# Giving every padding slot its own row of the scattered expert-output tensor, and the Vector engine's destination arithmetic for it

A Trainium2 kernel in raw Bass, reviewed for correctness before it was run.

## The reference

~~~python
import numpy as np
import jax
import jax.numpy as jnp
def _softmax(x, axis=-1):
    return jax.nn.softmax(x, axis=axis)
def _gelu(x):
    return jax.nn.gelu(x, approximate=True)
def _silu(x):
    return jax.nn.silu(x)
def _sigmoid(x):
    return jax.nn.sigmoid(x)
def _layernorm(x, axis=-1, eps=1e-05):
    m = jnp.mean(x, axis=axis, keepdims=True)
    v = jnp.var(x, axis=axis, keepdims=True)
    return (x - m) / jnp.sqrt(v + eps)
def _scatter_add(tgt, idx, src, axis=0):
    return tgt.at[idx].add(src)
def _segment_sum(src, seg, n):
    return jax.ops.segment_sum(src, seg, n)
kernel_name = 'mk_adaln_ffn_d1_seqx_r4_062ded'
def setup_inputs(seed: int=0):
    np.random.seed(seed)
    _w = jnp.asarray
    def _rec_inputs():
        import jax
        import jax.numpy as jnp
        _rk = jax.random.key(seed)
        x = -0.0002071 + 1 * jax.random.normal(jax.random.fold_in(_rk, 1), (64, 64, 256), jnp.float32)
        _lenS = 64 - jax.random.randint(jax.random.fold_in(_rk, 7), (64,), 0, max(1, 64 // 4) + 1, jnp.int32)
        _lenS2 = 64 - jax.random.randint(jax.random.fold_in(_rk, 8), (64,), 0, max(1, 64 // 4) + 1, jnp.int32)
        cond_8 = jax.random.uniform(jax.random.fold_in(_rk, 11), (64, 8), jnp.float32, 0.0, 0.983423)
        return (x, cond_8)
    x, cond_8 = _rec_inputs()
    def _L0_cond_setup():
        import jax, jax.numpy as jnp
        import numpy as np
        R = 16
        ALPHA = 32.0
        SCALING = ALPHA / R
        key = jax.random.key(seed)
        ks = jax.random.split(key, 6)
        B, T, C, O, E = (16, 375, 256, 256, 8)
        x = jax.random.normal(ks[0], (B, T, C), dtype=jnp.float32)
        w = jax.random.uniform(ks[1], (B, E), dtype=jnp.float32)
        W_base = jax.random.normal(ks[2], (O, C), dtype=jnp.float32) * 0.02
        b_base = jax.random.normal(ks[3], (O,), dtype=jnp.float32) * 0.02
        As = jax.random.normal(ks[4], (E, R, C), dtype=jnp.float32) * 0.02
        Bs = jax.random.normal(ks[5], (E, O, R), dtype=jnp.float32) * 0.02
        return {'x': x, 'w': w, 'W_base': W_base, 'b_base': b_base, 'As': As, 'Bs': Bs}
    _L0_cond_all = _L0_cond_setup()
    _L0_cond_in = {k: v for k, v in _L0_cond_all.items() if k in ('W_base', 'b_base', 'As', 'Bs')}
    del _L0_cond_all
    def _L0_ffn_setup():
        import jax, jax.numpy as jnp
        import numpy as np
        B, S, D = (1, 512, 256)
        E, K, F = (8, 2, 352)
        NS = 2
        SCALE = 2.5
        def _swiglu_mlp(x, wg, wu, wd):
            return jax.nn.silu(x @ wg) * (x @ wu) @ wd
        key = jax.random.key(seed)
        ks = jax.random.split(key, 8)
        s = 0.02
        return {'hidden_states': jax.random.normal(ks[0], (B, S, D), jnp.float32), 'gate_w': jax.random.normal(ks[1], (E, D), jnp.float32) * s, 'w_gate': jax.random.normal(ks[2], (E, D, F), jnp.float32) * s, 'w_up': jax.random.normal(ks[3], (E, D, F), jnp.float32) * s, 'w_down': jax.random.normal(ks[4], (E, F, D), jnp.float32) * s, 'sw_gate': jax.random.normal(ks[5], (D, F * NS), jnp.float32) * s, 'sw_up': jax.random.normal(ks[6], (D, F * NS), jnp.float32) * s, 'sw_down': jax.random.normal(ks[7], (F * NS, D), jnp.float32) * s}
    _L0_ffn_all = _L0_ffn_setup()
    _L0_ffn_in = {k: v for k, v in _L0_ffn_all.items() if k in ('gate_w', 'w_gate', 'w_up', 'w_down', 'sw_gate', 'sw_up', 'sw_down')}
    del _L0_ffn_all
    return {'x': x, 'cond_8': cond_8, 'L0_cond_W_base': _L0_cond_in['W_base'], 'L0_cond_b_base': _L0_cond_in['b_base'], 'L0_cond_As': _L0_cond_in['As'], 'L0_cond_Bs': _L0_cond_in['Bs'], 'L0_ffn_gate_w': _L0_ffn_in['gate_w'], 'L0_ffn_w_gate': _L0_ffn_in['w_gate'], 'L0_ffn_w_up': _L0_ffn_in['w_up'], 'L0_ffn_w_down': _L0_ffn_in['w_down'], 'L0_ffn_sw_gate': _L0_ffn_in['sw_gate'], 'L0_ffn_sw_up': _L0_ffn_in['sw_up'], 'L0_ffn_sw_down': _L0_ffn_in['sw_down']}
def reference(x, cond_8, L0_cond_W_base, L0_cond_b_base, L0_cond_As, L0_cond_Bs, L0_ffn_gate_w, L0_ffn_w_gate, L0_ffn_w_up, L0_ffn_w_down, L0_ffn_sw_gate, L0_ffn_sw_up, L0_ffn_sw_down):
    import jax
    import jax.numpy as jnp
    def _L0_cond_ref(x, w, W_base, b_base, As, Bs):
        import jax, jax.numpy as jnp
        import numpy as np
        R = 16
        ALPHA = 32.0
        SCALING = ALPHA / R
        out = jnp.einsum('btc,oc->bto', x, W_base) + b_base
        h = jnp.einsum('btc,erc->bter', x, As)
        lora = jnp.einsum('bter,eor,be->bto', h, Bs, w)
        return out + lora * SCALING
    def _L0_ffn_ref(hidden_states, gate_w, w_gate, w_up, w_down, sw_gate, sw_up, sw_down):
        import jax, jax.numpy as jnp
        import numpy as np
        B, S, D = (1, 512, 256)
        E, K, F = (8, 2, 352)
        NS = 2
        SCALE = 2.5
        def _swiglu_mlp(x, wg, wu, wd):
            return jax.nn.silu(x @ wg) * (x @ wu) @ wd
        identity = hidden_states
        x = hidden_states.reshape(-1, hidden_states.shape[-1])
        T = x.shape[0]
        logits = x.astype(jnp.float32) @ gate_w.astype(jnp.float32).T
        scores = jax.nn.softmax(logits, axis=-1)
        topk_w, topk_i = jax.lax.top_k(scores, K)
        topk_w = topk_w / (topk_w.sum(-1, keepdims=True) + 1e-20) * SCALE
        combine = jnp.zeros((T, E), jnp.float32).at[jnp.arange(T)[:, None], topk_i].set(topk_w)
        g = jax.nn.silu(jnp.einsum('td,edf->etf', x, w_gate)) * jnp.einsum('td,edf->etf', x, w_up)
        expert_out = jnp.einsum('etf,efd->etd', g, w_down)
        y = jnp.einsum('te,etd->td', combine, expert_out).astype(x.dtype)
        y = y.reshape(identity.shape)
        return y + _swiglu_mlp(identity, sw_gate, sw_up, sw_down)
    x = x + _L0_ffn_ref(_L0_cond_ref(x, cond_8, L0_cond_W_base, L0_cond_b_base, L0_cond_As, L0_cond_Bs), L0_ffn_gate_w, L0_ffn_w_gate, L0_ffn_w_up, L0_ffn_w_down, L0_ffn_sw_gate, L0_ffn_sw_up, L0_ffn_sw_down)
    return x
_drawn_inputs = setup_inputs
def setup_inputs(seed=0):
    import zlib
    import numpy as np
    out = dict(_drawn_inputs(seed))
    spreads = {}
    factors = {}
    for name, (base, spread) in spreads.items():
        noise = np.random.default_rng([zlib.crc32(name.encode()), seed]).standard_normal(out[name].shape)
        drawn = base * np.exp(spread * noise) if base else spread * noise
        out[name] = jnp.asarray(drawn.astype(out[name].dtype))
    for name, factor in factors.items():
        out[name] = (out[name] * factor).astype(out[name].dtype)
    return out
~~~

## The kernel before

This version failed with a data race:

~~~text
RaceCondition: Single-core race (core 0)
WRITE(y_rows) without proper synchronization with prior op WRITE(y_rows) that updates s_sc2 to 272, but this WRITE only waited on s_sc2 >= 256. Both are SDMA packets (numbered per (queue, engine) ring, over the whole run, in the order their producers registered them): prior is packet #137 on SWDGE queue 0 (qPoolDynamic) engine 10; current is packet #138 on SWDGE queue 0 (qPoolDynamic) engine 10: same ring (engine 10), but no packet from #137 up to (not including) #138 carries DMB or WB, and a bit on the later packet itself orders nothing before it. Remedy: DMB or WB on the earlier packet (or o [cut]
Prior Instruction I-1183 :  PL DMACopy out=[dt.float32@y_rows_set:[[256, 8320], [1, 256]]] in=[dt.float32@y_sb_set+512:[[1024, 128], [1, 256]], dt.int32@dst_i_set+66:[[71, 128], [1, 1]], R[Pool_last_index_1181]] queue=qPoolDynamic mode=Copy oob_is_err=True cce_op=AluOpType.bypass single_packet=False ant_dge_precooked=False  update:S[s_sc2]+=16
Current Instruction I-1189 :  PL DMACopy out=[dt.float32@y_rows_set:[[256, 8320], [1, 256]]] in=[dt.float32@y_sb_set+768:[[1024, 128], [1, 256]], dt.int32@dst_i_set+67:[[71, 128], [1, 1]], R[Pool_last_index_1187]] queue=qPoolDynamic mode=Copy oob_is_err=True cce_op=AluOpType.bypass single_packet=False ant_dge_precooked=False  update:S[s_sc3]+=16
~~~

Parts that the change does not touch are left out, as marked.

~~~python
from contextlib import ExitStack
import concourse.bass as bass
from concourse import mybir
F32 = mybir.dt.float32
F32R = mybir.dt.float32r
BF16 = mybir.dt.bfloat16
F16 = mybir.dt.float16
U16 = mybir.dt.uint16
I32 = mybir.dt.int32
ALU = mybir.AluOpType
ACT = mybir.ActivationFunctionType
AX = mybir.AxisListType
P = 128
TOPK = 2
LORA_SCALING = 2.0
ROUTED_SCALE = 2.5
def adaln_moe(nc, x, cond, w_base, b_base, lora_a, lora_b, gate_w, w_gate, w_up, w_down,
              sw_gate, sw_up, sw_down, out):
    NB, SEQ, D = x.shape
    E, RANK, _ = lora_a.shape
    F = w_gate.shape[2]
    FS = sw_gate.shape[1]
    T = NB * SEQ
    NT = T // P
    K = D // P
    ER = E * RANK
    DX = D + E
    FULL = F // P
    REST = F - FULL * P
    FC = FULL + 1
    NBLK = (TOPK * T + E * (P - 1)) // P
    NBLKP = NBLK + NBLK % 2
    GT = 512
    TG = GT // P
    NG = T // GT
    GB = GT // SEQ
    SFULL = FS // P
    HALF = FS - SFULL * P
    NC = SFULL + 1
    SW = 2 * FS
    NPG = 5
    NPRE = NPG * NC
    UE = NPRE
    UP = NPRE + NBLK
    TURN = 12
    WARM = 14
    RANK_AT = 5
    PADS = NBLK - TOPK * T // P
    ROW = 2 * D + 16
    assert K == 2 and ER == P and E == 8 and HALF == 64 and GT % SEQ == 0 and NG == 8 and NC == 6
    x_rows = x.rearrange("b s d -> (b s) d")
    out_rows = out.rearrange("b s d -> (b s) d")
    x1_dram = nc.dram_tensor("x1_halves", (T, 2 * D), U16, kind="Internal").ap()
    base_dram = nc.dram_tensor("base_rows", (NPG * GT, D), F32, kind="Internal").ap()
    slot_dram = nc.dram_tensor("slot_rows", (NBLK * P, ROW), U16, kind="Internal").ap()
    y_dram = nc.dram_tensor("y_rows", (TOPK * T + P, D), F32, kind="Internal").ap()
    with ExitStack() as ctx:
        def sb(name, shape, dt=F32, where=ctx):
            return where.enter_context(nc.sbuf_tensor(name, shape, dt))
        def sem(name):
            return ctx.enter_context(nc.semaphore(name))
        bank = [ctx.enter_context(nc.psum_tensor(f"bank{i}", [P, 512], F32)) for i in range(8)]
        ident = sb("ident", [P, P])
        spare = sb("spare", [1, 4])
        top_w = [sb(f"top_w{c}", [P, NT]) for c in range(TOPK)]
        dst_i = sb("dst_i", [P, NBLK], I32)
        came = sb("came", [P, NBLK, 2], U16)
        pad_i = sb("pad_i", [P, PADS], I32)
        blk_e = sb("blk_e", [1, NBLKP], I32)
        sg_h = sb("sg_h", [P, K, SW], F32R)
        sd_h = sb("sd_h", [P, NC, D], F32R)
        with ExitStack() as own:
            sg_own = sb("sg_own", [P, K, SW], F32, own)
            sd_own = sb("sd_own", [P, NC, D], F32, own)
        sg_l = sb("sg_l", [P, K, SW], F32R)
        sd_l = sb("sd_l", [P, NC, D], F32R)
        xs_h = [sb("xs_h1", [P, K, GT], F32R)]
        with ExitStack() as own:
            xs_w = [sb("xs_w1", [P, K, GT], F32, own)]
        xs_l = [sb("xs_l1", [P, K, GT], F32R)]
        raw = sb("raw", [P, 2 * K, GT], U16)
        with ExitStack() as proj:
            xt_h = [sb(f"xt_h{i}", [P, K, GT], F32R, proj) for i in range(2)]
            xt_l = [sb(f"xt_l{i}", [P, K, GT], F32R, proj) for i in range(2)]
            x1_half = [sb(f"x1_half{i}", [P, TG, 2 * D], U16, proj) for i in range(2)]
        gt_h = [sb(f"gt_h{i}", [P, GT], F32R) for i in range(2)]
        gt_l = [sb(f"gt_l{i}", [P, GT], F32R) for i in range(2)]
        with ExitStack() as own:
            sb("act_of_block", [P, F], F32, own)
            g = sb("g", [P, F], F32, own)
            empty = sb("empty", [P, ROW], U16, own)
            assert F * 4 + ROW <= 4 * GT
        act = sb("act", [P, GT])
        with ExitStack() as own:
            marks = sb("marks", [P, NT, 2], U16, own)
            slot_i = sb("slot_i", [P, TOPK, NT], I32, own)
            top_v = [sb(f"top_v{c}", [P, NT], F32, own) for c in range(TOPK)]
            red_w = sb("red_w", [P, NT], F32, own)
            stage = [sb(f"stage{i}", [P, TG, ROW], U16, own) for i in range(2)]
        assert NT * 6 + TG * ROW <= GT + 8 * D
        sb("act_end", [P, GT])
        turned = [sb(f"turned{i}", [P, 2 * K, P], U16) for i in range(4)]
        rt_h = [sb(f"rt_h{i}", [P, D], F32R) for i in range(2)]
        with ExitStack() as own:
            rt_w = [sb(f"rt_w{i}", [P, D], F32, own) for i in range(2)]
        rt_l = [sb(f"rt_l{i}", [P, D], F32R) for i in range(2)]
        y_sb = sb("y_sb", [P, TG, D])
        GU, DN = K * 2 * F, FC * D
        REC = GU + DN
        HI, LO = 0, E * REC
        PAD = NT // 2
# ... lines 112 to 145 left out
        red, ee, bend, bbase, tokens_to, pad_cmp, pads_f, slot_f, blk_cmp, blk_ef = inside("g", LO + 7 * REC, [
            ("red", [P, NT], F32), ("ee", [P, E, E], F32), ("bend", [P, E], F32), ("bbase", [P, E], F32),
            ("tokens_to", [P, E], F32), ("pad_cmp", [P, PADS, E], F32), ("pads_f", [P, PADS], F32),
            ("slot_f", [P, TOPK, NT], F32), ("blk_cmp", [1, NBLKP, E], BF16), ("blk_ef", [1, NBLKP], F32)])
        with ExitStack() as own:
            raw_p = sb("raw_p", [P, 2 * K, GT], U16, own)
# ... lines 152 to 155 left out
            acc = [sb(f"acc{j}", [P, TG, D], F32, own) for j in range(NG)]
            pick = [[sb(f"pick{c}_{j}", [P, TG, D], F32, own) for j in range(NG)] for c in range(TOPK)]
        assert K * GT * 3 + NG * 3 * TG * D <= 2 * E * REC
        w_all = sb("w_all", [P, 2, E, REC], F32R)
# ... lines 160 to 183 left out
        s_pad = [sem(f"s_pad{i}") for i in range(PADS)]
        s_came, s_dst, s_ids = sem("s_came"), sem("s_dst"), sem("s_ids")
        s_turn = [sem(f"s_turn{i}") for i in range(4)]
        s_xslv = sem("s_xslv")
# ... lines 188 to 193 left out
        TX, MAIN, HB = bank[0:2], [bank[2], bank[3], bank[4], bank[6]], bank[5]
        G_B, U_B, Y_B = [bank[0], bank[2]], [bank[1], bank[3]], bank[4:6]
        RANK_B = bank[6]
        NB_AT = (NT + 1) * E
        PC_AT = NB_AT + E
        IOTA_AT = PC_AT + E
        assert IOTA_AT + NBLKP <= 512
        EG, EU, TB, YE = bank[0], bank[1], bank[2], bank[6:8]
# ... lines 202 to 224 left out
        N_SPART = 6
# ... lines 226 to 229 left out
        N_PART = 4
        BY_V = (2, 3, 4)
        TURN_OF = [0, 1, 2, 3, 4, 5, 7, 6]
        def all_put(n):
            return s_put[n % 4], 16 * TOPK * TG * (n // 4 + 1)
        STORE_AT = (2, 5, 7)
        @block.sync
        def _(sp):
# ... lines 238 to 342 left out
            store_base(NPG - 1)
            for i in range(4, NBLK):
                turn_rows(i)
            def load_sums(j):
                start = base_dram if j < NPG else x_rows
                sp.dma_start(acc[j][:], start[j * GT:(j + 1) * GT, :].rearrange("(t p) d -> p t d", p=P)).then_inc(s_acc[j], 16)
                for c in range(TOPK):
                    r = c * T + j * GT
                    sp.dma_start(pick[c][j][:], y_dram[r:r + GT, :].rearrange("(t p) d -> p t d", p=P)).then_inc(s_acc[j], 16)
            def store_own(j):
                for h in range(2):
# ... lines 354 to 357 left out
            def store_early(j):
                sp.wait_ge(s_emix, TOPK * TG * (j + 1))
                sp.dma_start(out_rows[j * GT:(j + 1) * GT, :].rearrange("(t p) d -> p t d", p=P), acc[j][:]).then_inc(s_out, 16)
            sp.wait_ge(s_D, UP)
            sp.wait_ge(s_base, 16 * NPG)
            load_raw(NPG + 1, raw_p)
            for i in range(4):
                sp.wait_ge(s_sc[i], 16 * ((NBLK - i + 3) // 4))
            load_sums(NPG)
            load_sums(0)
# ... lines 368 to 381 left out
            last = NG - 1
            for n, (first, end) in ((0, (0, 2)), (2, (3, 4))):
                sp.wait_ge(s_fin, 2 * last + n + 1)
                r = last * GT
                sp.dma_start(out_rows[r + first * P:r + end * P, :].rearrange("(t p) d -> p t d", p=P),
                             acc[last][:, first:end, :]).then_inc(s_out, 16)
            sp.wait_ge(s_out, 16 * (2 * (NG - NPG) + 1 + NPG))
        @block.gpsimd
        def _(pool):
# ... lines 391 to 395 left out
            def before_dma():
                pool.wait_ge(s_pool, n_pool[0])
                n_pool[0] += 1
                pool.tensor_tensor(spare[0:1, 1:2], spare[0:1, 0:1], spare[0:1, 0:1], ALU.add).then_inc(s_pool, 1)
            pool.memset(spare[:], 0.0)
            link(pool.memset(ident[:], 1.0))
            pool.affine_select(out=ident[:], in_=ident[:], compare_op=ALU.is_equal, fill=0.0, base=0,
                               pattern=[[-1, P]], channel_multiplier=1).then_inc(s_ident, 1)
            small = dict(allow_small_or_imprecise_dtypes=True)
            pool.iota(down_e[:], pattern=[[-1, E]], base=E, channel_multiplier=0, **small)
            pool.iota(step128[:], pattern=[[P, NT]], base=0, channel_multiplier=0, **small)
            pool.iota(iota_pad[:], pattern=[[P, PADS]], base=0, channel_multiplier=1, **small)
            pool.iota(dst_i[:], pattern=[[P, NBLK]], base=0, channel_multiplier=1)
            pool.iota(iota_blk[:], pattern=[[1, NBLKP]], base=0, channel_multiplier=0, **small)
            pool.memset(ones[:], 1.0)
            link(pool.memset(tri[:], 1.0))
            link(pool.affine_select(out=tri[:], in_=tri[:], compare_op=ALU.is_gt, fill=0.0, base=0,
                                    pattern=[[1, P]], channel_multiplier=-1))
            link(pool.memset(upto[:], 1.0))
            link(pool.affine_select(out=upto[:], in_=upto[:], compare_op=ALU.is_ge, fill=0.0, base=0,
                                    pattern=[[1, E], [-1, E]], channel_multiplier=0))
            for buf in upto_tile:
                pool.memset(buf[:, 0:PAD, :], 0.0)
            pool.memset(mark[:, 0:PAD, :], 0.0)
            pool.memset(mark[:, PAD + NT, :], 0.0).then_inc(s_const, 1)
            pool.wait_ge(s_const, 1)
            def shared_low(i):
                own_ap, hi, lo = shared_part(i)
                pool.wait_ge(s_shi, i + 1)
                pool.tensor_tensor(lo, own_ap, hi.bitcast(F32), ALU.subtract).then_inc(s_slo, 1)
            def routed_low(e):
                for i in range(N_PART):
                    own_ap, hi, lo = routed_part(e, i)
                    pool.wait_ge(s_whi, TURN_OF[e] * N_PART + i + 1)
                    pool.tensor_tensor(lo, own_ap, hi.bitcast(F32), ALU.subtract).then_inc(s_wlo, 1)
            def split_low(j):
                b = xs_of(j)
                for k in range(K):
                    pool.wait_ge(s_xsh, 2 * j + k + 1)
                    pool.tensor_tensor(xs_l[b][:, k, :], xs_w[b][:, k, :], xs_h[b][:, k, :].bitcast(F32),
                                       ALU.subtract).then_inc(s_xsl, 1)
            def into_slots(rows, where, done):
                pool.indirect_dma_start(slot_dram, bass.IndirectOffsetOnAxis(ap=where, axis=0), rows, None).then_inc(done, 16)
            for i in range(N_SPART):
                shared_low(i)
            split_low(0)
            routed_low(0)
            pool.wait_ge(s_x1, NT)
            link(pool.iota(slot_i[:, 0, :], pattern=[[P, NT]], base=0, channel_multiplier=1))
            pool.tensor_copy(marks[:, :, 0], slot_i[:, 0, :]).then_inc(s_ids, 1)
            split_low(1)
            pool.wait_ge(s_mark, 1)
            src, d, step = mark, 1, 0
            while d < NT:
                dst = upto_tile[step % 2]
                link(pool.tensor_tensor(dst[:, PAD:PAD + NT, :], src[:, PAD:PAD + NT, :],
                                        src[:, PAD - d:PAD + NT - d, :], ALU.add))
                src, d, step = dst, 2 * d, step + 1
            assert d == 2 * PAD and src is upto_tile[(step - 1) % 2]
            pool.tensor_copy(spare[0:1, 3:4], spare[0:1, 0:1]).then_inc(s_sums, 1)
            for i in range(2):
                pool.wait_ge(s_x1st[i], 16 * (NG // 2))
            for b in range(2):
                ins = pool.memset(stage[b][:, :, 2 * D + 2:ROW], 0)
            link(ins)
            pool.wait_ge(s_slot_i, 1)
            for n in range(NG):
                b = n % 2
                pool.wait_ge(s_stage[b], 16 * (n // 2 + 1))
                link(pool.tensor_copy(stage[b][:, :, 2 * D:2 * D + 2], marks[:, n * TG:(n + 1) * TG, :]))
                for r in range(TG):
                    t = n * TG + r
                    for c in range(TOPK):
                        into_slots(stage[b][:, r, :], slot_i[:, c, t:t + 1], s_put[n % 4])
                    if (n, r) == (NG - 1, 1):
                        pool.wait_ge(*all_put(n - 1))
                        pool.wait_ge(s_top_w, 1)
                        link(pool.memset(empty[:].bitcast(F32), 0.0))
                        link(pool.iota(empty[:, 2 * D:2 * D + 2].bitcast(I32), pattern=[[0, 1]], base=T - 2 ** 16,
                                       channel_multiplier=1))
            pool.wait_ge(s_pad_i, 1)
            for n in range(PADS):
                into_slots(empty[:], pad_i[:, n:n + 1], s_pad[n])
            pool.wait_ge(s_dst, 1)
            def scatter(i):
                pool.wait_ge(s_y, i + 1)
                before_dma()
                pool.indirect_dma_start(y_dram, bass.IndirectOffsetOnAxis(ap=dst_i[:, i:i + 1], axis=0),
                                        y_sb[:, i % 4, :], None).then_inc(s_sc[i % 4], 16)
            for i in range(NBLK):
                if i == 14:
                    split_low(NPG)
                scatter(i)
            for j in range(NPG + 1, NG):
                split_low(j)
        @block.tensor
        def _(pe):
            def turn_x(i):
                pe.wait_ge(s_xin[i % 2], 16 * (i // 2 + 1))
                if i >= 1:
                    pe.wait_ge(s_txl, 2 * i)
                for k in range(K):
                    for t in range(TG):
                        mm = pe.transpose(TX[k][:, t * P:(t + 1) * P], xin[i % 2][:, t, k * P:(k + 1) * P], ident[:])
                    mm.then_inc(s_tx, 1)
            def lora_in(i):
                h, lo = xt_h[i % 2], xt_l[i % 2]
                for k in range(K):
                    pe.wait_ge(s_txh, 2 * i + k + 1)
                    pe.matmul(HB[:, 0:GT], at_h[:, k, :], h[:, k, :], start=(k == 0), stop=False)
                    pe.matmul(HB[:, 0:GT], at_l[:, k, :], h[:, k, :], start=False, stop=False)
                for k in range(K):
                    pe.wait_ge(s_txl, 2 * i + k + 1)
                    mm = pe.matmul(HB[:, 0:GT], at_h[:, k, :], lo[:, k, :], start=False, stop=(k == K - 1))
                mm.then_inc(s_H, 1)
            def main(i, t):
                if i >= 1:
                    pe.wait_ge(s_x1, TG * (i - 1) + t + 1)
                for k in range(K):
                    three_pass(pe, MAIN[t][:, 0:DX], xt_h[i % 2][:, k, t * P:(t + 1) * P],
                               xt_l[i % 2][:, k, t * P:(t + 1) * P], wa_h[:, k, :], wa_l[:, k, :], k == 0, k == K - 1)
            def lora_out(i, t):
                if t == 0:
                    pe.wait_ge(s_hwl, i + 1)
                three_pass(pe, MAIN[t][:, 0:DX], hw_h[:, t * P:(t + 1) * P], hw_l[:, t * P:(t + 1) * P],
                           b_h[:], b_l[:], False, True, skip=True).then_inc(s_p, 1)
            pe.wait_ge(s_ident, 1)
            for _ in range(WARM):
                pe.transpose(bank[5][:, 0:P], ident[:], ident[:])
            pe.wait_ge(s_da, 16)
            for k in range(K):
                mm = pe.transpose(bank[7][:, k * P:(k + 1) * P], a_raw[:, k * P:(k + 1) * P], ident[:])
            mm.then_inc(s_aT, 1)
            turn_x(0)
            pe.wait_ge(s_dg, 16)
# ... lines 531 to 626 left out
            def rank():
                pe.wait_ge(s_const, 1)
                pe.wait_ge(s_sums, 1)
                W = (NT + 1) * E
# ... lines 631 to 692 left out
            e_step(1, 1, before, expert, None)
            n_turns = (NBLK - 3) // TURN
            with pe.Fori(0, n_turns) as q:
                before = expert_of(q * TURN + 1)
# ... lines 697 to 701 left out
            before, expert = expert_of(i - 1), expert_of(i)
            for n in range(i, NBLK):
                before, expert = expert, e_step(n, n % 2, before, expert, None if n + 1 == NBLK else n + 1)
            e_turn_g(NBLK - 1)
            for v, (j, c) in enumerate(order[NPRE:]):
                gate(j, c)
                if v >= 2:
                    down(*order[NPRE + v - 2])
                if v == 0:
                    e_down(NBLK - 1, (NBLK - 1) % 2, before)
                up(j, c)
            for last in order[-2:]:
                down(*last)
        @block.scalar
        def _(sc):
# ... lines 717 to 859 left out
            for n in range(PADS):
                sc.wait_ge(s_pad[n], 16)
            sc.dma_start(came[:], slot_dram[:, 2 * D:2 * D + 2].rearrange("(b p) n -> p b n", p=P)).then_inc(s_came, 16)
            for i in range(1, NBLK):
                if i + 1 < NBLK:
                    r_word_high(i + 1)
                e_high(i - 1)
                if i + 1 < NBLK:
                    r_high(i + 1)
                if 8 <= i < 14:
# ... lines 870 to 874 left out
                e_silu(i)
            e_high(NBLK - 1)
            for u in range(UP, UP + (NG - NPG) * NC):
                j, c = NPG + (u - UP) // NC, (u - UP) % NC
# ... lines 879 to 885 left out
        def _(v):
            v.wait_ge(s_dcond, 16)
            v.tensor_scalar(cond_er[:].rearrange("b (e r) -> b e r", e=E),
                            cond_in[:].rearrange("b (e r) -> b e r", r=1).broadcast_to([NB, E, RANK]),
                            LORA_SCALING, None, ALU.mult).then_inc(s_cond, 1)
            v.wait_ge(s_ath, 1)
            v.tensor_tensor(at_l[:].rearrange("p k r -> p (k r)"), bank[7][:, 0:K * P],
# ... lines 893 to 897 left out
            def lora_weigh(i):
# ... lines 899 to 902 left out
                v.tensor_tensor(HB[:, 0:GT].rearrange("p (b o) -> p b o", b=GB),
                                HB[:, 0:GT].rearrange("p (b o) -> p b o", b=GB), w, ALU.mult).then_inc(s_hw, 1)
            def hw_low(i):
                v.wait_ge(s_hwh, i + 1)
                v.tensor_tensor(hw_l[:], HB[:, 0:GT], hw_h[:].bitcast(F32), ALU.subtract).then_inc(s_hwl, 1)
            def add_bias(i, t):
# ... lines 909 to 912 left out
                if i >= 2 and t == 0:
                    v.wait_ge(s_half, 2 * (i - 1))
                    v.wait_ge(s_exp_in, i - 1)
                v.tensor_tensor(x1[i % 2][:, t, :], MAIN[t][:, 0:DX], bias[:], ALU.add).then_inc(s_x1, 1)
            x_low(0, 0)
            x_low(0, 1)
# ... lines 919 to 955 left out
            def routing():
                v.wait_ge(s_const, 1)
                v.wait_ge(s_exp, NG)
                yield link(v.tensor_reduce(red[:], prob[:], AX.X, ALU.add))
                yield link(v.reciprocal(red[:], red[:]))
                yield link(v.tensor_tensor(prob[:], prob[:], over_e(red), ALU.mult))
                for c, p in enumerate((prob, prob2)):
                    yield link(v.tensor_reduce(top_v[c][:], p[:], AX.X, ALU.max))
                    yield link(v.tensor_tensor(tmp[:], p[:], over_e(top_v[c]), ALU.is_equal))
                    yield link(v.tensor_tensor(tmp[:], tmp[:], down_e[:].rearrange("p (o e) -> p o e", o=1)
                                               .broadcast_to([P, NT, E]), ALU.mult))
                    yield link(v.tensor_reduce(red[:], tmp[:], AX.X, ALU.max))
                    yield link(v.tensor_tensor(hot[c][:], tmp[:], over_e(red), ALU.is_equal))
                    if c == 0:
                        yield link(v.scalar_tensor_tensor(out=prob2[:].rearrange("p t e -> p (t e)"),
                                                          in0=hot[0][:].rearrange("p t e -> p (t e)"), scalar=-2.0,
                                                          in1=prob[:].rearrange("p t e -> p (t e)"),
                                                          op0=ALU.mult, op1=ALU.add), 3)
                v.tensor_tensor(mark[:, PAD:PAD + NT, :], hot[0][:], hot[1][:], ALU.add).then_inc(s_mark, 1)
                yield 1
            def weights():
                yield small(v.tensor_tensor(red_w[:], top_v[0][:], top_v[1][:], ALU.add))
                yield small(v.tensor_scalar(red_w[:], red_w[:], 1e-20, None, ALU.add))
                yield link(v.reciprocal(red_w[:], red_w[:]))
                for c in range(TOPK):
                    yield small(v.tensor_tensor(top_w[c][:], top_v[c][:], red_w[:], ALU.mult))
                    ins = v.tensor_scalar(top_w[c][:], top_w[c][:], ROUTED_SCALE, None, ALU.mult)
                    yield small(ins) if c == 0 else 1
                ins.then_inc(s_top_w, 1)
            def places():
# ... lines 986 to 989 left out
                yield link(v.tensor_tensor(over, RANK_B[:, NT * E:(NT + 1) * E].rearrange("p (e o) -> p e o", o=1)
                                           .broadcast_to([P, E, NT]),
                                           step128[:].rearrange("p (o t) -> p o t", o=1).broadcast_to([P, E, NT]),
                                           ALU.is_gt))
                yield link(v.tensor_reduce(nb, over, AX.X, ALU.add))
                yield small(v.tensor_tensor(ee[:], upto[:],
                                            nb.rearrange("p (o e) -> p o e", o=1).broadcast_to([P, E, E]), ALU.mult))
                yield small(v.tensor_reduce(bend[:], ee[:], AX.X, ALU.add))
                yield small(v.tensor_tensor(bbase[:], bend[:], nb, ALU.subtract))
                yield small(v.tensor_scalar(bbase[:], bbase[:], float(P), None, ALU.mult))
                yield link(v.tensor_tensor(ranks.rearrange("p (t e) -> p t e", e=E), ranks.rearrange("p (t e) -> p t e", e=E),
                                           bbase[:].rearrange("p (o e) -> p o e", o=1).broadcast_to([P, NT, E]),
                                           ALU.add))
                for c in range(TOPK):
                    yield link(v.tensor_tensor(prob[:], ranks.rearrange("p (t e) -> p t e", e=E), hot[c][:], ALU.mult))
                    yield link(v.tensor_reduce(slot_f[:, c, :], prob[:], AX.X, ALU.add))
                v.wait_ge(s_ids, 1)
                v.tensor_copy(marks[:, :, 1], slot_f[:, 0, :])
                v.tensor_copy(slot_i[:], slot_f[:]).then_inc(s_slot_i, 1)
                yield 1
                yield small(v.tensor_tensor(ee[:], upto[:],
                                            n_of.rearrange("p (o e) -> p o e", o=1).broadcast_to([P, E, E]), ALU.mult))
                yield small(v.tensor_reduce(tokens_to[:], ee[:], AX.X, ALU.add))
                yield small(v.tensor_tensor(tokens_to[:], n_of, tokens_to[:], ALU.subtract))
                yield small(v.tensor_tensor(pads_to, tokens_to[:], bbase[:], ALU.add))
                yield small(v.tensor_tensor(pad_cmp[:],
                                            iota_pad[:].rearrange("p (b o) -> p b o", o=1).broadcast_to([P, PADS, E]),
                                            pads_to.rearrange("p (o e) -> p o e", o=1).broadcast_to([P, PADS, E]), ALU.is_ge))
                yield small(v.tensor_tensor(pad_cmp[:], n_of.rearrange("p (o e) -> p o e", o=1).broadcast_to([P, PADS, E]),
                                            pad_cmp[:], ALU.mult))
                yield small(v.tensor_reduce(pads_f[:], pad_cmp[:], AX.X, ALU.add))
                v.tensor_tensor(pad_i[:], pads_f[:], iota_pad[:], ALU.add).then_inc(s_pad_i, 1)
                yield 1
                yield small(v.tensor_copy(RANK_B[:, IOTA_AT:IOTA_AT + NBLKP], iota_blk[:]))
                yield link(v.tensor_tensor(blk_cmp[:],
# ... lines 1025 to 1027 left out
                                           ALU.is_ge), 4)
                yield link(v.tensor_reduce(blk_ef[:], blk_cmp[:], AX.X, ALU.add), 4)
                v.tensor_scalar(blk_e[:], blk_ef[:], float(E - 1), None, ALU.min).then_inc(s_blk, 1)
                yield 1
            def some(todo, cost):
                while cost > 0:
                    cost -= next(todo, cost)
            def mul(j, c):
                u = unit(j, c)
                v.wait_ge(s_act, u + 1)
                if c < SFULL:
                    v.wait_ge(s_U, n_up(u))
                    v.tensor_tensor(U_B[c % 2][:, 0:GT], U_B[c % 2][:, 0:GT], act[:], ALU.mult).then_inc(s_g, 1)
                else:
                    v.tensor_tensor(G_B[c % 2][0:HALF, 0:GT], G_B[c % 2][HALF:P, 0:GT], act[HALF:P, :], ALU.mult
                                    ).then_inc(s_g, 1)
            def g_low(j, c):
# ... lines 1045 to 1056 left out
            def final(j, to):
                for h in range(2):
# ... lines 1059 to 1062 left out
                    if j == NG - 1 and h == 1:
                        for t in range(2):
                            v.tensor_tensor(to[:, 2 + t, :], Y_B[1][:, t * D:(t + 1) * D], to[:, 2 + t, :], ALU.add
                                            ).then_inc(s_fin, 1)
                    else:
                        rows_of = to[:, 2 * h:2 * h + 2, :].rearrange("p t d -> p (t d)")
                        v.tensor_tensor(rows_of, Y_B[h][:, 0:2 * D], rows_of, ALU.add).then_inc(s_fin, 1)
            def base(j):
                v.wait_ge(s_res, 16 * (j + 1))
                final(j, y_sb)
            def r_word_low(i):
                v.wait_ge(s_turn[i % 4], 16 * (i // 4 + 1))
                if i >= 2:
                    v.wait_ge(s_U, n_up(UE + i - 2))
                words = rt_w[i % 2][:].bitcast(U16).rearrange("p (k s h) -> p k s h", k=K, h=2)
                v.tensor_copy(words[:, :, :, 0], turned[i % 4][:, 0:K, :]).then_inc(s_rlo, 1)
            def r_low(i):
                v.wait_ge(s_rth, i + 1)
                v.tensor_tensor(rt_l[i % 2][:], rt_w[i % 2][:], rt_h[i % 2][:].bitcast(F32), ALU.subtract
                                ).then_inc(s_rtl, 1)
            def weights_low(e, i):
                own_ap, hi, lo = routed_part(e, i)
                v.wait_ge(s_whi, TURN_OF[e] * N_PART + i + 1)
                v.tensor_tensor(lo, own_ap, hi.bitcast(F32), ALU.subtract).then_inc(s_wlo, 1)
            def rows_low(j, k):
                b = xs_of(j)
                v.wait_ge(s_xsh, 2 * j + k + 1)
                v.tensor_tensor(xs_l[b][:, k, :], xs_w[b][:, k, :], xs_h[b][:, k, :].bitcast(F32), ALU.subtract
                                ).then_inc(s_xslv, 1)
            todo, place, weigh = routing(), places(), weights()
            steps_at = {0: (0, 8), 1: (3, 6), 2: (3, 6), 3: (1, 0)}
            places_at = {4: (0, 4), 5: (3, 6), 6: (3, 6), 7: (3, 8), 8: (3, 1000)}
            low_at = {9: (1, 0), 10: (1, 2), 11: (2, 2), 13: (2, 0), 14: (3, 2), 15: (3, 0), 16: (4, 0), 17: (4, 2), 19: (5, 0), 20: (5, 2),
                      22: (7, 0), 23: (7, 2), 26: (6, 0), 27: (6, 2)}
            for u in range(NPRE):
                j, c = divmod(u, NC)
                mul(j, c)
                for steps, at in ((todo, steps_at), (place, places_at)):
                    some(steps, at.get(u, (0, 0))[0])
                g_low(j, c)
                if c == 0 and j >= 1:
                    base(j - 1)
                for steps, at in ((todo, steps_at), (place, places_at)):
                    some(steps, at.get(u, (0, 0))[1])
                if c in (2, 3) and j + 1 in BY_V:
                    rows_low(j + 1, c - 2)
                if u in low_at:
                    e, i = low_at[u]
                    weights_low(e, i)
                    weights_low(e, i + 1)
                if u == NPRE - 5:
                    some(weigh, 1000)
            def e_mul(i):
                v.wait_ge(s_act, UE + i + 1)
                v.wait_ge(s_U, n_up(UE + i))
                if i >= 1:
                    v.wait_ge(s_gT_e, i)
                v.tensor_tensor(g[:, 0:F], EU[:, 0:F], act[:, 0:F], ALU.mult).then_inc(s_g, 1)
            def e_low(i):
                v.wait_ge(s_gh, UE + i + 1)
                v.tensor_tensor(gt_l[i % 2][:, 0:FC * P], TB[:, 0:FC * P], gt_h[i % 2][:, 0:FC * P].bitcast(F32),
                                ALU.subtract).then_inc(s_gl, 1)
            def e_y(i):
                v.wait_ge(s_D, UE + i + 1)
                if i < 4:
                    v.wait_ge(s_base, 16 * NPG)
                else:
                    v.wait_ge(s_sc[i % 4], 16 * (i // 4))
                v.tensor_reduce(y_sb[:, i % 4, :], YE[i % 2][:, 0:2 * D].rearrange("p (h d) -> p d h", h=2), AX.X, ALU.add).then_inc(s_y, 1)
            def destinations():
                v.wait_ge(s_came, 16)
                link(v.tensor_tensor(dst_i[:], came[:, :, 1], dst_i[:], ALU.not_equal))
                v.scalar_tensor_tensor(out=dst_i[:], in0=dst_i[:], scalar=float(T), in1=came[:, :, 0],
                                       op0=ALU.mult, op1=ALU.add).then_inc(s_dst, 1)
            r_word_low(0)
            r_low(0)
            r_word_low(1)
            e_mul(0)
            r_low(1)
            base(NPG - 1)
            for i in range(1, NBLK):
                if i + 1 < NBLK:
                    r_word_low(i + 1)
                if i >= 2:
                    e_y(i - 2)
                e_low(i - 1)
                if i + 1 < NBLK:
                    r_low(i + 1)
                e_mul(i)
                if i == 2:
                    destinations()
            e_y(NBLK - 2)
            e_low(NBLK - 1)
            e_y(NBLK - 1)
            def mix(j, to, picks, counted, before, some_of):
                for n in some_of:
                    c, t = divmod(n, TG)
                    if c == 1:
                        v.wait_ge(counted, before + t + 1)
                    v.scalar_tensor_tensor(out=to[:, t, :], in0=picks[c][:, t, :], scalar=top_w[c][:, j * TG + t:j * TG + t + 1],
                                           in1=to[:, t, :], op0=ALU.mult, op1=ALU.add).then_inc(counted, 1)
            def sums(j, first, end):
                v.wait_ge(s_acc[j], 16 * (1 + TOPK))
                counted, before = (s_emix, TOPK * TG * j) if j < NPG else (s_mix, TOPK * TG * (j - NPG))
                mix(j, acc[j], [pick[c][j] for c in range(TOPK)], counted, before, range(first, end))
            one_at = {(5, 3): (5, 4), (5, 4): (0, 2), (5, 5): (0, 3), (6, 1): (1, 3), (6, 2): (6, 0), (6, 3): (6, 5),
                      (6, 4): (2, 3), (6, 5): (2, 4), (7, 1): (3, 5), (7, 2): (7, 4), (7, 3): (4, 3)}
            sums_at = {(5, 2): [(5, 0, 4)], (5, 3): [(5, 5, 8), (0, 0, 2)], (5, 5): [(0, 4, 8)],
                       (6, 0): [(1, 0, 3)], (6, 1): [(1, 4, 8)], (6, 2): [(6, 1, 5)], (6, 3): [(6, 6, 8), (2, 0, 3)],
                       (6, 5): [(2, 5, 8), (3, 0, 2)], (7, 0): [(3, 2, 5)], (7, 1): [(3, 6, 8), (7, 0, 4)],
                       (7, 2): [(7, 5, 8), (4, 0, 3)], (7, 3): [(4, 4, 8)]}
            for n in range((NG - NPG) * NC):
                j, c = NPG + n // NC, n % NC
                mul(j, c)
                if (j, c) in one_at:
                    of, first = one_at[(j, c)]
                    sums(of, first, first + 1)
                g_low(j, c)
                if c == 0 and j > NPG:
                    v.wait_ge(s_mix, TOPK * TG * (j - NPG))
                    final(j - 1, acc[j - 1])
                for some_of in sums_at.get((j, c), []):
                    sums(*some_of)
            v.wait_ge(s_mix, TOPK * TG * (NG - NPG))
            final(NG - 1, acc[NG - 1])
_INS = ['x', 'cond_8', 'L0_cond_W_base', 'L0_cond_b_base', 'L0_cond_As', 'L0_cond_Bs', 'L0_ffn_gate_w',
        'L0_ffn_w_gate', 'L0_ffn_w_up', 'L0_ffn_w_down', 'L0_ffn_sw_gate', 'L0_ffn_sw_up', 'L0_ffn_sw_down']
def kernel(**inputs):
    import numpy as _np
    import concourse.bacc as _bacc
    from concourse import mybir as _mybir
    from concourse.bass_utils import run_bass_kernel_spmd as _run
    nc = _bacc.Bacc("TRN2", target_bir_lowering=False, num_devices=1)
    arrays, args = {}, []
    for name in _INS:
        a = _np.ascontiguousarray(inputs[name])
        arrays[f"in_{name}_dram"] = a
        args.append(nc.dram_tensor(f"in_{name}_dram", a.shape, _mybir.dt.from_np(a.dtype), kind="ExternalInput").ap())
    args.append(nc.dram_tensor("out_0_dram", inputs['x'].shape, _mybir.dt.float32, kind="ExternalOutput").ap())
# ... lines 1202 to 1205 left out
~~~

## The change

The padding slots of all expert blocks used to share P spare rows at the end of `y_rows`, so scatters of different blocks wrote the same rows. The change enlarges `y_rows` to `TOPK * T + NBLK * P` rows and marks every padding row with the constant token T. `destinations()` then adds the slot's own index to the destination of a padding slot, using the finished `empty` buffer as scratch. No two scatters then name the same row, and the stores need no further ordering.

~~~diff
--- before.py
+++ after.py
@@ -52,9 +52,9 @@
     out_rows = out.rearrange("b s d -> (b s) d")
     x1_dram = nc.dram_tensor("x1_halves", (T, 2 * D), U16, kind="Internal").ap()
     base_dram = nc.dram_tensor("base_rows", (NPG * GT, D), F32, kind="Internal").ap()
     slot_dram = nc.dram_tensor("slot_rows", (NBLK * P, ROW), U16, kind="Internal").ap()
-    y_dram = nc.dram_tensor("y_rows", (TOPK * T + P, D), F32, kind="Internal").ap()
+    y_dram = nc.dram_tensor("y_rows", (TOPK * T + NBLK * P, D), F32, kind="Internal").ap()
     with ExitStack() as ctx:
         def sb(name, shape, dt=F32, where=ctx):
             return where.enter_context(nc.sbuf_tensor(name, shape, dt))
         def sem(name):
@@ -471,9 +471,9 @@
                         pool.wait_ge(*all_put(n - 1))
                         pool.wait_ge(s_top_w, 1)
                         link(pool.memset(empty[:].bitcast(F32), 0.0))
                         link(pool.iota(empty[:, 2 * D:2 * D + 2].bitcast(I32), pattern=[[0, 1]], base=T - 2 ** 16,
-                                       channel_multiplier=1))
+                                       channel_multiplier=0))
             pool.wait_ge(s_pad_i, 1)
             for n in range(PADS):
                 into_slots(empty[:], pad_i[:, n:n + 1], s_pad[n])
             pool.wait_ge(s_dst, 1)
@@ -1130,16 +1130,15 @@
                     v.wait_ge(s_sc[i % 4], 16 * (i // 4))
                 v.tensor_reduce(y_sb[:, i % 4, :], YE[i % 2][:, 0:2 * D].rearrange("p (h d) -> p d h", h=2), AX.X, ALU.add).then_inc(s_y, 1)
             def destinations():
                 v.wait_ge(s_came, 16)
-                link(v.tensor_tensor(dst_i[:], came[:, :, 1], dst_i[:], ALU.not_equal))
-                v.scalar_tensor_tensor(out=dst_i[:], in0=dst_i[:], scalar=float(T), in1=came[:, :, 0],
-                                       op0=ALU.mult, op1=ALU.add).then_inc(s_dst, 1)
-            r_word_low(0)
-            r_low(0)
-            r_word_low(1)
-            e_mul(0)
-            r_low(1)
+                token, first = came[:, :, 0], came[:, :, 1]
+                beyond = empty[:, 0:2 * NBLK].bitcast(I32)
+                v.scalar_tensor_tensor(out=beyond, in0=first, scalar=float(2 ** 16 - 1), in1=dst_i[:],
+                                       op0=ALU.is_equal, op1=ALU.mult)
+                link(v.tensor_tensor(dst_i[:], first, dst_i[:], ALU.not_equal))
+                link(v.scalar_tensor_tensor(out=dst_i[:], in0=dst_i[:], scalar=float(T), in1=token, op0=ALU.mult, op1=ALU.add))
+                v.tensor_tensor(dst_i[:], dst_i[:], beyond, ALU.add).then_inc(s_dst, 1)
             base(NPG - 1)
             for i in range(1, NBLK):
                 if i + 1 < NBLK:
                     r_word_low(i + 1)
~~~

## The check

The check is the build for the chip, then a run in the instruction-level simulator with its race detector on. The run must end, and the outputs must be finite and agree with the reference within bounds. The ways it can end:

A. it passes
B. a data race: two accesses to the same memory (SBUF, PSUM or DRAM) that nothing orders, a PSUM bank conflict among them
C. a semaphore race: a wait that different increments can meet, or an increment or clear that is not ordered with a wait and can change what the wait sees
D. deadlock or hang: instructions wait on each other for ever, whether the build finds the cycle, the simulator stops, or the run times out
E. NaN or inf turns up in an output or on the way
F. wrong values: finite, but they differ from the reference by more than the check allows
G. a read of memory that was never written or still holds another tile's data, or an access out of bounds
H. the build refuses the kernel: no space, an operand or instruction that the hardware rules do not allow, or a check of the builder such as low-precision accumulation
I. the chip stops the program with an error

## The review, before the run

**Padding marker.** The iota now has `base=T - 2 ** 16` and `channel_multiplier=0`. With T = 4096 the int32 is -61440, so the low half is 4096 and the high half is 65535. `came[:, :, 0]` is then T and `came[:, :, 1]` is 65535 on every padding row. No real row holds 65535 there, since its first slot is below 71 * 128 = 9088.

**Destination values.** `dst_i` starts as the slot number b * 128 + p.
- For a padding slot, `beyond` is the slot number, `not_equal` gives 1, and the result is 4096 + 4096 + slot.
- The largest value is 8192 + 9087 = 17279, the last row of the enlarged tensor.
- For a real slot, `beyond` is 0 and the result is token or T + token, as before.
- All values are exact in fp32. The pads are distinct, so the reported overlap between scatters is gone. The final sums read only rows below 2T.

**Scratch in `empty`.** 71 int32 values fit in 142 of 528 uint16 columns.
- The last readers are the `into_slots(empty[:], ...)` DMAs. The Scalar queue waits for each `s_pad[n]` before it issues the load of `came`, and the Vector engine waits `s_came`. That is ordered.
- By the allocation order, `empty` lies behind `act_of_block` and `g`, and ends before `turned`. Block arithmetic does not touch it.
- The first `scalar_tensor_tensor` reads `dst_i` before the linked `not_equal` overwrites it. The final add follows two linked instructions. The add is safe; between the first two instructions stands no wait.

**`s_dst`.** It still has one increment, on the last write of `dst_i`, and Pool waits for 1. Safe.

**Vector program around `destinations()`: the place that deserves the least trust.** The same hunk deletes five calls that followed the function: `r_word_low(0)`, `r_low(0)`, `r_word_low(1)`, `e_mul(0)` and `r_low(1)`. Nothing replaces them. The Vector stream now goes from the shared-expert loop to `base(NPG - 1)` and then to `for i in range(1, NBLK)`.

That loop calls `r_word_low(i + 1)` and `r_low(i + 1)`, so its first block is 2. It calls `e_mul(i)` from 1. Blocks 0 and 1 have no other producer of their low halfwords or low parts, and block 0 has no other `e_mul`.

Trace of the waits:
- `r_word_low(0)` would fill half of each fp32 word of `rt_w[0]` and raise `s_rlo` to 1. Scalar needs those words before it can round block 0 into `rt_h`, and its handshake is `s_rlo` (that code is not shown). `s_rlo` stays 0.
- PE needs `rt_h` and `rt_l` of block 0 for its gate and up products. `r_low(0)` was the only first increment of `s_rtl`.
- Vector reaches `r_word_low(2)` at i = 1. Since 2 >= 2, it executes `v.wait_ge(s_U, n_up(UE + 0))`, which needs the up product of block 0.
- That product waits for the missing rows. Every later Vector increment stands behind this wait in program order, so no later increment can substitute for a missing one.

The circle is Vector on `s_U`, PE on block 0's rows, and Scalar on `s_rlo`. If PE interleaves block 0 with the last shared `down`, Vector already stops in `base(NPG - 1)`. Were this passed, `e_low(0)` would still wait for a `g` that no `e_mul(0)` produced.

**Can something else fail first?** Up to this point the program is the earlier one, which ran as far as its block-3 scatter. Apart from the deleted calls, the only differences are a constant in an iota and the size of `y_rows`. No scatter to `y_rows` is reached, so neither the old race nor a wrong value can show. The operand forms (mixed uint16 and int32, a bitcast slice of `empty`) resemble ones already accepted.

A 1%, B 2%, C 1%, D 92%, E 0.5%, F 1%, G 1%, H 1%, I 0.5%.

Forecast: D

## The result

The version deadlocked.

~~~text
DeadlockException: Deadlock detected!
simulate(): machine quiescent with 7 timeline(s) still parked — deadlock:
  core 0 I-195: parked on SemWait { wait: SyncWait { sync_type: semaphore, id: 165, ant_name: Some("s_fin"), wait_mode: sem_ge_imm, wait_value: Some(10), wait_reg: None }, receive_overhead_ns: 0 }
  core 0 I-5697: parked on SemWait { wait: SyncWait { sync_type: semaphore, id: 199, ant_name: Some("s_rlo"), wait_mode: sem_ge_imm, wait_value: Some(1), wait_reg: None }, receive_overhead_ns: 4 }
  core 0 I-7153: parked on SemWait { wait: SyncWait { sync_type: semaphore, id: 164, ant_name: Some("s_first"), wait_mode: sem_ge_imm, wait_value: Some(5), wait_reg: None }, receive_overhead_ns: 7 }
  core 0 I-7155: parked on DeviceAcquire { device: Engine { engine: DVE, component: WAIT_STAGE }, role: OTHER, parts: DeviceParts { mask: 65535, mode: 0 } }
  core 0 I-7157: parked on DeviceAcquire { device: Engine { engine: DVE, component: WAIT_STAGE }, role: OTHER, parts: DeviceParts { mask: 65535, mode: 0 } }
  core 0 I-779: parked on SemWait { wait: SyncWait { sync_type: semaphore, id: 192, ant_name: Some("s_dst"), wait_mode: sem_ge_imm, wait_value: Some(1), wait_reg: None }, receive_overhead_ns: 8 }
  core 0 I-8387: parked on SemWait { wait: SyncWait { sync_type: semaphore, id: 202, ant_name: Some("s_rtl"), wait_mode: sem_ge_imm, wait_value: Some(1), wait_reg: None }, receive_overhead_ns: 12 }
  Core 0: DVE waits for PE, PE waits for DVE.
  The program has branches, so an instruction said to be still to come may never run.
  Core 0: DVE is stuck at I-7153 (TensorTensor, kernel.py:1069): s_first (Sem164) is 4 and must be >= 5. PE I-2577 (Matmult, kernel.py:623) would add 1, but comes 24 instructions after I-8387, where PE is stuck; 3 more instructions would add to it.
  Core 0: PE is stuck at I-8387 (FusedRegOps, just before kernel.py:217): s_rtl (Sem202) is 0 and must be >= 1. DVE I-7162 (TensorTensor, kernel.py:1081) would add 1, but comes 5 instructions after I-7153, where DVE is stuck; 68 more instructions would add to it.
  Core 0: ACT is stuck at I-5697 (EventSemaphore, just before kernel.py:827): s_rlo (Sem199) is 0 and must be >= 1. DVE I-7158 (TensorCopy, kernel.py:1078) would add 1, but comes 3 instructions after I-7153, where DVE is stuck; 68 more instructions would add to it.
  Core 0: SP is stuck at I-195 (DMACopy, kernel.py:312): s_fin (Sem165) is 8 and must be >= 10. DVE I-7153 (TensorTensor, kernel.py:1069) would add 1, but DVE is stuck at it; 8 more instructions would add to it.
[cut]
~~~

## The repair

A later version passed the same check. Against the failing version:

~~~diff
--- before.py
+++ after.py
@@ -1132,18 +1132,23 @@
             def destinations():
                 v.wait_ge(s_came, 16)
                 token, first = came[:, :, 0], came[:, :, 1]
                 beyond = empty[:, 0:2 * NBLK].bitcast(I32)
                 v.scalar_tensor_tensor(out=beyond, in0=first, scalar=float(2 ** 16 - 1), in1=dst_i[:],
                                        op0=ALU.is_equal, op1=ALU.mult)
                 link(v.tensor_tensor(dst_i[:], first, dst_i[:], ALU.not_equal))
                 link(v.scalar_tensor_tensor(out=dst_i[:], in0=dst_i[:], scalar=float(T), in1=token, op0=ALU.mult, op1=ALU.add))
                 v.tensor_tensor(dst_i[:], dst_i[:], beyond, ALU.add).then_inc(s_dst, 1)
+            r_word_low(0)
+            r_low(0)
+            r_word_low(1)
+            e_mul(0)
+            r_low(1)
             base(NPG - 1)
             for i in range(1, NBLK):
                 if i + 1 < NBLK:
                     r_word_low(i + 1)
                 if i >= 2:
                     e_y(i - 2)
                 e_low(i - 1)
                 if i + 1 < NBLK:
                     r_low(i + 1)
~~~

## Why

**Lines at fault.** The hunk that rewrites `destinations()` also deletes the five calls after it: `r_word_low(0)`, `r_low(0)`, `r_word_low(1)`, `e_mul(0)`, `r_low(1)`. No other line does this work for blocks 0 and 1. The loop `for i in range(1, NBLK)` calls `r_word_low(i + 1)` and `r_low(i + 1)`, so it starts at block 2, and its first `e_mul(i)` is block 1.

The tool's counts confirm it. NBLK is (8192 + 1016) // 128 = 71. For `s_rlo` and for `s_rtl` the tool names one Vector instruction plus "68 more". That is 69 increments, for blocks 2 to 70. With the deleted calls there would be 71.

**Where Vector stands.** I-7153 is at kernel.py:1069, the `v.tensor_tensor(rows_of, Y_B[h][:, 0:2 * D], ...)` of `final`. `s_fin` is 8, which is two increments for each of `base(0)` to `base(3)`, so I-7153 is the first half of `base(NPG - 1)`. It waits for `s_first` >= 5 and finds 4.

**Order in each stream.**
- Vector: first I-7153. Three instructions later comes I-7158 (line 1078, the `tensor_copy` of `r_word_low`), and five later I-7162 (line 1081, the subtraction of `r_low`). By the count above these belong to block 2.
- PE: first I-8387, which waits for `s_rtl` >= 1. Then, 24 instructions later, I-2577, which adds to `s_first`.

**The circle.** Vector waits at I-7153 for the increment of I-2577, which stands behind PE's wait. PE waits at I-8387 for an increment of `s_rtl`, and the nearest one left in Vector's program stands behind I-7153. Neither can move.

In the earlier program `r_low(0)` stood before `base(NPG - 1)`, so `s_rtl` became 1 before Vector asked for `s_first`.

**The others follow.**
- Scalar waits for `s_rlo` >= 1, which `r_word_low(0)` used to give.
- SP waits for `s_fin` >= 10, the two increments of `base(NPG - 1)`.
- I-779 waits for `s_dst`, which matches Pool's `pool.wait_ge(s_dst, 1)`. `destinations()` runs only at `i == 2`, behind Vector's stop.
- I-7155 and I-7157 are held at Vector's own wait stage.

**The repair.** It puts the five calls back in the same place, before `base(NPG - 1)`, and changes nothing else. `r_word_low(0)` lets Scalar round block 0, `r_low(0)` raises `s_rtl` to 1, PE passes I-8387 and reaches I-2577, and `base(NPG - 1)` gets its `s_first`. It is a cure: the missing producers are back, and no wait was weakened.

The larger `y_rows`, the `channel_multiplier=0` marker and the arithmetic with `beyond` have nothing to do with the hang. They stand unchanged in the version that passes, so the check finds no fault in them, and the earlier write-write race is not reported there.

**Not settled.** Restoring fewer than five calls was not run. `r_low(0)`, behind `r_word_low(0)`, would have met PE's wait on the reported circle, and `r_word_low(0)` Scalar's wait beside it. By the code, `r_word_low(1)`, `r_low(1)` and `e_mul(0)` supply data that nothing else does, but the run stopped before their absence could show. The lines that hold PE's and Scalar's waits are left out above and are known only through the tool's message.

## On a chip

The same program would hang on a chip, because each engine runs its own stream in order and the next increments of `s_rtl` and `s_first` each stand, in the stream that makes them, behind that engine's wait for the other. This rests on the code and the tool's message, and on the Trainium skill, "Debugging Trainium Hangs", which lists an unsatisfiable set of semaphore waits among the usual causes of a kernel hang; no chip run is shown.

## The review in hindsight

The review was right. The deciding step was to read the deletions of the hunk as well as its additions: "The same hunk deletes five calls that followed the function". It then checked that the loop does not stand in for them: "so its first block is 2". The parked waits on `s_rlo` and `s_rtl`, both at 0, are the ones it predicted.

Its main trace put Vector's stop one step too late, at the `s_U` wait of `r_word_low(2)`. The tool shows Vector stopped earlier, in `base(NPG - 1)`, waiting for `s_first`. The review allowed for that: "If PE interleaves block 0 with the last shared `down`, Vector already stops in `base(NPG - 1)`." The PE lines that would have decided between the two are left out above, so this is no fault of the reading. Both places belong to the same missing producers and would give the same letter.

Its findings that the destination values, the scratch in `empty` and `s_dst` are safe are borne out by the later version, which keeps those lines and passes.

One detail was misread: the earlier program did not stop at "its block-3 scatter". The race message names `dst_i_set+66` and `dst_i_set+67`, so the scatters are those of blocks 66 and 67; `s_sc3` is the semaphore of 67 % 4. The earlier program ran further than the review said, so its conclusion stands.

## What to carry to other kernels

When a hunk rewrites a helper in a hand-synchronised kernel, read its deleted lines as carefully as its new ones, above all the calls that prime a software pipeline before its loop. Take the index at which the steady loop starts, list the trips it does not cover, and find the line that produces each of them. For each semaphore, count the increments left in the whole program against what the waiters need: here 69 for 71 blocks. Then check that the first increment does not stand behind a wait that depends on it.
